# A change to a kernel

A Trainium2 kernel in raw Bass. Each change is traced through the code before it is run; then its result is given, and at the end why.

## The inputs

From the reference program:

~~~python
kernel_name = 'mk_xattn_ffn_d1_seqx_r8_09ea27'
~~~

The reference program's inputs, by name, type and shape:

~~~text
x: float32 [16, 64, 256]
ctx_2048: float32 [16, 64, 256]
L0_xattn_w: float32 [256]
L0_xattn_u: float32 [256]
L0_ffn_gate_w: float32 [256, 32]
L0_ffn_w_gate: float32 [32, 256, 96]
L0_ffn_w_up: float32 [32, 256, 96]
L0_ffn_w_down: float32 [32, 96, 256]
~~~

## The kernel

This version passes the check below. Parts that the changes do not touch are left out, as marked.

~~~python
from contextlib import ExitStack
import concourse.bass as bass
from concourse import mybir
F32 = mybir.dt.float32
F32R = mybir.dt.float32r
BF16 = mybir.dt.bfloat16
ALU = mybir.AluOpType
ACT = mybir.ActivationFunctionType
AX = mybir.AxisListType
P = 128
TOP = 8
EPS = 1e-5
START_MAX = -1e38
RESET = -2e38
NO_WEIGHT = -1e4
# ... lines 16 to 26 stand in the diff
        assert self.count - self.entered == self.per_turn, (self.count - self.entered, self.per_turn)
        self.count += (turns - 1) * self.per_turn
        self.turn = None
class Unit:
    def __init__(self, n, tile, tiles, slot, norms, capped):
        self.n, self.tile, self.tiles, self.slot = n, tile, tiles, slot
        self.first_norm, self.second_norm = norms or (None, None)
        self.capped = capped
def program(nc, x, ctx_in, decay, bonus, gate_w, w_gate, w_up, w_down, out):
    NB, S, C = x.shape
    E, _, INTER = w_gate.shape
    T = NB * S
    TILES = T // P
    HALF = T // 2
    HT = TILES // 2
    KT = C // P
    BPT = P // S
    NT = 2
    BK = NT * BPT * KT
    SP1 = S + 1
    CAP = 2 * (T * TOP // E)
    FT = E * INTER // P
    EG = 4
    GT = EG * INTER // P
    GF = EG * INTER
    GROUPS = E // EG
# ... lines 53 to 55 left out
    xt = x.rearrange("b s c -> (b s) c").rearrange("(n p) c -> p n c", p=P)
# ... lines 57 to 61 left out
    with ExitStack() as stack:
        def sb(name, shape, dt=F32):
            return stack.enter_context(nc.sbuf_tensor(name, shape, dt))
        def sem(name):
# ... lines 66 to 71 left out
        expert3 = sb("expert3", [3 * E, E], BF16)
        spread = sb("spread", [3 * E, E, INTER], BF16)
        table_in, table_out = sb("table_in", [P, 1]), sb("table_out", [P, 1])
        neg_half = sb("neg_half", [P, HT])
        decay_sb = sb("decay_sb", [P, KT])
        bonus_sb = sb("bonus_sb", [P, KT])
        decays = sb("decays", [P, BK, SP1])
        gate_sb = sb("gate_sb", [P, KT, E])
        gate_hi = sb("gate_hi", [P, KT, E], F32R)
        gate_lo = sb("gate_lo", [P, KT, E], F32R)
        x_sb = sb("x_sb", [P, TILES, C])
# ... lines 83 to 87 left out
        route = sb("route", [3 * E, T], BF16)
        counts = sb("counts", [P, E])
        def sets(name, shape, dt=F32):
            return [sb(f"{name}{i}", shape(n), dt) for i, n in enumerate((NT, NT, 1))]
        PAIRS = BPT * KT
# ... lines 93 to 95 left out
        kpad, vpad, opad, ev2 = (sets(name, lambda n: [P, n * PAIRS, SP1]) for name in ("kpad", "vpad", "opad", "ev2"))
        diffs = sets("diffs", lambda n: [P, 2, n * PAIRS, S])
        expo = sets("expo", lambda n: [P, 4, n * PAIRS, SP1])
        fact = expo[0:2] + [sb("fact2", [P, 4, PAIRS, SP1])]
        state = sets("state", lambda n: [P, 2, n * PAIRS, SP1])
        mixed = sets("mixed", lambda n: [P, KT * n * P])
        def route_sets(name, shape, dt=F32):
            return [sb(f"{name}{i}", shape(n), dt) for i, n in enumerate((HT, 1))]
        expd, replaced, rank, wts, rest = (
            route_sets(name, lambda n: [P, n, E]) for name in ("expd", "replaced", "rank", "wts", "rest"))
        top, neg_max = route_sets("top", lambda n: [P, n, TOP]), route_sets("neg_max", lambda n: [P, n])
        top_sum = route_sets("top_sum", lambda n: [P, 2, n])
        mask = route_sets("mask", lambda n: [P, n, E], BF16)
        parts = route_sets("parts", lambda n: [P, n, 3 * E], BF16)
# ... lines 110 to 120 left out
        bank = [stack.enter_context(nc.psum_tensor(f"bank{i}", [P, 512], F32)) for i in range(8)]
# ... lines 122 to 126 left out
        logits_ps = [bank[4][:, 0:HT * E], bank[7][:, 256:256 + E]]
        ranks_ps = [bank[4][:, 0:(HT + 1) * E], bank[7][:, 288:288 + 2 * E]]
        parts_ps = [bank[4][:, 256:512].bitcast(BF16), bank[7][:, 384:384 + P // 2].bitcast(BF16)]
        out_ps = (bank[5], bank[7])
        x_landed = [sem(f"x_landed{i}") for i in range(3)]
        ctx_landed, tile_landed = sem("ctx_landed"), sem("tile_landed")
        small_landed = sem("small_landed")
        raw_landed = [sem(f"raw_landed{i}") for i in range(2)]
        out_stored = sem("out_stored")
        pool_chain, dve_chain, act_chain = sem("pool_chain"), sem("dve_chain"), sem("act_chain")
        consts_ready, settled, tables_ready = sem("consts_ready"), sem("settled"), sem("tables_ready")
        p_ready, num_ready = sem("p_ready"), sem("num_ready")
        silu_fetched = sem("silu_fetched")
        gate_hi_ready, gate_ready = sem("gate_hi_ready"), sem("gate_ready")
        var_ready, rstd_ready = sem("var_ready"), sem("rstd_ready")
        k_normed, k_turned, v_turned = sem("k_normed"), sem("k_turned"), sem("v_turned")
        k_ready, v_ready, steps_ready = sem("k_ready"), sem("v_ready"), sem("steps_ready")
        den_ready, inv_ready, e2v_ready = sem("den_ready"), sem("inv_ready"), sem("e2v_ready")
        expo_ready, fact_ready, mixed_ready, mixed_turned = sem("expo_ready"), sem("fact_ready"), sem("mixed_ready"), sem("mixed_turned")
        h_normed, h_turned, h_hi_ready, h_lo_ready = sem("h_normed"), sem("h_turned"), sem("h_hi_ready"), sem("h_lo_ready")
        logits_ready, max_ready, expd_ready = sem("logits_ready"), sem("max_ready"), sem("expd_ready")
        mask_ready, ranks_ready, parts_ready, parts_turned, route_ready = sem("mask_ready"), sem("ranks_ready"), sem("parts_ready"), sem("parts_turned"), sem("route_ready")
        ev_ready, h_lo_kept = sem("ev_ready"), sem("h_lo_kept")
        w_hi_ready, w_lo_ready = sem("w_hi_ready"), sem("w_lo_ready")
        w_turned, g_ready, u_ready, down_done = sem("w_turned"), sem("g_ready"), sem("u_ready"), sem("down_done")
        s_ready, t1_ready, t_ready, t_hi_ready, t_lo_ready = sem("s_ready"), sem("t1_ready"), sem("t_ready"), sem("t_hi_ready"), sem("t_lo_ready")
        y_copied = [sem(f"y_copied{k}") for k in range(KT)]
        y_turned, out_ready = sem("y_turned"), sem("out_ready")
        first_units = [Unit(n, NT * n, NT, n, (n, n + 3), False) for n in range(2)]
# ... lines 156 to 165 left out
        STEPS = GROUPS * GT
        TURN_STEPS = 2 * GT
        def raw_parts(slot, part):
            r = raw[slot][:, part, :]
            if part < 2:
                return r.rearrange("p (e k i) -> p k e i", e=EG, k=KT)
            return r
        def split_view(w, slot, part):
            v = w[slot][:, part, :]
            if part < 2:
                return v.rearrange("p (k e i) -> p k e i", e=EG, k=KT)
            return v
        def up_weight(w, slot, part, k, j):
            at = k * GF + j * P
            return w[slot][:, part, at:at + P]
        def down_weight(w, slot, j, m):
            return w[slot][:, 2, j * C:(j + 1) * C].rearrange("p (c k) -> p k c", k=KT)[:, m, :]
# ... lines 183 to 190 stand in the diff
                for part, w in ((0, wg_dram), (1, wu_dram)):
                    sp.dma_start(raw[slot][:, part, :].rearrange("p (e n) -> p e n", e=EG),
                                 w[:, experts, :]).then_inc(raw_landed[slot], 16)
                sp.dma_start(raw[slot][:, 2, :].rearrange("p (n c) -> p n c", n=GT),
                             wd_dram[:, bass.ds(group * GT, GT), :]).then_inc(raw_landed[slot], 16)
            sp.dma_start(ctx_tile[:], ct[:, HT:HT + 1, :]).then_inc(tile_landed, 16)
            load(0, 0)
            load(1, 1)
            def load_context(n):
                sp.wait_ge(v_turned, n)
                sp.dma_start(ctx_tile[:], ct[:, bass.ds(n + 2, 1), :]).then_inc(tile_landed, 16)
            def reload(half, slot, it, group):
                done = it * 6 + (half * GROUPS + slot + 1) * 3
                sp.wait_ge(w_hi_ready, done)
                sp.wait_ge(w_lo_ready, done)
                load(slot, group)
            for half in range(2):
                with sp.Fori(0, TURNS - 1) as it:
                    if half == 0:
                        load_context(it + 3)
                    for slot in range(2):
                        reload(half, slot, it, it * 2 + (2 + slot))
# ... lines 213 to 215 left out
            for quarter in range(4):
                sp.wait_ge(out_ready, quarter + 1)
                tiles = slice(quarter * NT, (quarter + 1) * NT)
                sp.dma_start(ot[:, tiles, :], x1[:, tiles, :]).then_inc(out_stored, 16)
            sp.wait_ge(out_stored, 64)
        @block.gpsimd
        def _(pool):
            pool.sem_inc(t_lo_ready, 1)
            chain = Chain(pool, pool_chain)
# ... lines 225 to 229 left out
            chain.link(pool.memset(earlier[:], 1.0))
            pool.affine_select(out=ident[:], in_=ident[:], compare_op=ALU.not_equal, fill=1.0, base=0,
                               pattern=[[-1, P]], channel_multiplier=1).then_inc(consts_ready, 1)
# ... lines 233 to 236 left out
            for part in range(3):
                chain.link(pool.affine_select(out=expert3[:], in_=expert3[:], compare_op=ALU.not_equal, fill=1.0,
                                              base=-part * E, pattern=[[-1, E]], channel_multiplier=1))
            pool.memset(neg_half[:], -0.5).then_inc(consts_ready, 1)
            def split_low(slot, part, group):
                pool.wait_ge(w_hi_ready, group * 3 + part + 1)
                if not isinstance(group, int) or group >= 2:
                    pool.wait_ge(down_done, (group - 1) * GT + 2)
                pool.tensor_tensor(split_view(wlo, slot, part), raw_parts(slot, part),
                                   split_view(whi, slot, part).bitcast(F32), ALU.subtract).then_inc(w_lo_ready, 1)
            pool.wait_ge(consts_ready, 2)
            def power(u, norm):
                pool.wait_ge(var_ready, norm + 1)
                pool.tensor_tensor(rstd[u.slot][:], var[u.slot][:], neg_half[:, 0:u.tiles], ALU.pow).then_inc(rstd_ready, 1)
            def state_values(u):
                pool.wait_ge(v_ready, u.n + 1)
                pool.wait_ge(steps_ready, u.n + 1)
                pool.tensor_tensor(ev2[u.slot][:], fact[u.slot][:, 3], vpad[u.slot][:], ALU.mult).then_inc(e2v_ready, 1)
            def numerators(u):
                pool.wait_ge(p_ready, u.n + 1)
                num = diffs[u.slot][:, 0]
                chain.link(pool.tensor_tensor(num, fact[u.slot][:, 2, :, 1:], state[u.slot][:, 0, :, 0:S], ALU.mult))
                pool.tensor_tensor(num, num, opad[u.slot][:, :, 1:], ALU.add).then_inc(num_ready, 1)
            def new_values(u):
                pool.wait_ge(fact_ready, u.n + 1)
                pool.tensor_tensor(opad[u.slot][:, :, 1:], fact[u.slot][:, 0, :, 1:], vpad[u.slot][:, :, 1:],
                                   ALU.mult).then_inc(ev_ready, 1)
# ... lines 264 to 266 left out
            for u in (*first_units, early):
                power(u, u.first_norm)
            for u in first_units:
                state_values(u)
                new_values(u)
            for u in first_units:
                numerators(u)
            for part in range(2):
                split_low(0, part, 0)
            for u in first_units:
                power(u, u.second_norm)
            state_values(early)
            new_values(early)
            split_low(0, 2, 0)
            power(early, early.second_norm)
            def product_low(n, k):
                pool.wait_ge(t_hi_ready, n + 2)
                pool.wait_ge(down_done, n + 1)
# ... lines 285 to 294 stand in the diff
                    if ahead == 1 or not final:
                        split_low(ahead % 2, k % GT, it * 2 + (half * GROUPS + ahead))
                    if back and k == 0:
                        keep_low(back)
                    if front and k == 2:
                        state_values(front)
                        new_values(front)
            with pool.Fori(0, TURNS - 1) as it:
                turn(0, it, later(it + 3), later(it + 2))
            turn(0, TURNS - 1, None, later(TURNS + 1))
            with pool.Fori(0, TURNS - 1) as it:
                turn(1, it, None, None)
# ... lines 307 to 312 stand in the diff
            act.dma_start(gate_sb[:], gate_w.rearrange("(p k) e -> p k e", k=KT)).then_inc(small_landed, 16)
            act.wait_ge(small_landed, 48)
            nc.scalar.activation(gate_hi[:], gate_sb[:], ACT.Copy).then_inc(gate_hi_ready, 1)
            act.sem_inc(t_hi_ready, 1)
            act.sem_inc(silu_fetched, 1)
            chain = Chain(act, act_chain)
            def take(u, turned, at, pad, ready):
                act.wait_ge(turned, u.n + 1)
                to = pad[u.slot][:, :, 1:].rearrange("p (b k) s -> p k b s", k=KT)
                fr = at[u.slot][:, 0:KT * u.tiles * P].rearrange("p (k b s) -> p k b s", k=KT, s=S)
                nc.scalar.activation(to, fr, ACT.Copy).then_inc(ready, 1)
            def take_k(u):
                take(u, k_turned if u.slot < 2 else v_turned, k_ps, kpad, k_ready)
# ... lines 326 to 334 stand in the diff
                    last = nc.scalar.activation(kpad[u.slot][:, :, 1:], diffs[u.slot][:, 1], ACT.Ln)
                chain.link(last)
                for u in first_units:
                    inv = kpad[u.slot][:, :, 1:]
                    nc.scalar.activation(inv, inv, ACT.Exp, scale=-1.0).then_inc(inv_ready, 1)
            def spread_experts():
                act.wait_ge(consts_ready, 2)
                nc.scalar.activation(spread[:], expert3[:, :, None].to_broadcast([3 * E, E, INTER]), ACT.Copy).then_inc(tables_ready, 1)
            def take_h(u):
                act.wait_ge(h_turned, u.n + 1)
                cols = u.tiles * P
                fr = h_ps[u.slot][:, 0:KT * cols].rearrange("p (k t) -> p k t", k=KT)
                if u.slot < 2:
                    at = u.tile * P
                    nc.scalar.activation(h_hi[:, :, at:at + cols], fr, ACT.Copy).then_inc(h_hi_ready, 1)
# ... lines 350 to 353 left out
            def route_exps(u):
                act.wait_ge(max_ready, u.n + 1)
                for t in range(u.tiles):
                    last = nc.scalar.activation(expd[u.slot][:, t, :], logits_ps[u.slot][:, t * E:(t + 1) * E], ACT.Exp,
                                                bias=neg_max[u.slot][:, t:t + 1])
                last.then_inc(expd_ready, 1)
            def take_route(u):
                act.wait_ge(parts_turned, u.n + 1)
                cols = u.tiles * P
                fr = parts_ps[u.slot][0:3 * E, 0:cols]
# ... lines 364 to 367 left out
            def split_high(slot, part, group):
# ... lines 369 to 371 left out
                nc.scalar.activation(split_view(whi, slot, part), raw_parts(slot, part), ACT.Copy).then_inc(w_hi_ready, 1)
            for stage in (take_k, take_v):
                for u in first_units:
                    stage(u)
            exps(first_units[0])
            exps(first_units[1])
# ... lines 378 to 383 left out
            for part in (1, 2):
                split_high(0, part, 0)
            for u in first_units:
# ... lines 387 to 397 left out
            def turn(half, it, front, back, routed, first_turn=False, final=False):
                def all_exps():
# ... lines 400 to 403 left out
                    fetch_silu(it * 2)
# ... lines 405 to 408 left out
                if half == 0 and not first_turn:
                    fetch_silu(it * 2 - 1)
                for k in range(TURN_STEPS):
                    step(it * TURN_STEPS + (half * STEPS + k), k, beside.get(k) if half == 0 else None)
# ... lines 413 to 418 left out
                    if ahead == 1 or not final:
                        split_high(ahead % 2, k % GT, it * 2 + (half * GROUPS + ahead))
                    if back and k == TURN_STEPS - 1:
                        take_route(routed)
            def take_y(half):
                act.wait_ge(down_done, (half + 1) * STEPS + 2)
                if half:
                    act.wait_ge(y_turned, 2)
                for q in range(2):
                    cols = slice(q * NT * P, (q + 1) * NT * P)
                    nc.scalar.activation(y_sb[:, 0, cols], y_ps[0][:, cols], ACT.Copy).then_inc(y_copied[0], 1)
            turn(0, 0, later(3), later(2), later_routed(2), first_turn=True)
            with act.Fori(1, TURNS - 1) as it:
                turn(0, it, later(it + 3), later(it + 2), later_routed(it + 2))
            turn(0, TURNS - 1, None, later(TURNS + 1), later_routed(TURNS + 1))
            take_y(0)
            with act.Fori(0, TURNS - 1) as it:
                turn(1, it, None, None, None)
            turn(1, TURNS - 1, None, None, None, final=True)
            take_y(1)
        @block.tensor
        def _(pe):
            def turn_kv(u):
                if u is first_units[0]:
                    pe.wait_ge(consts_ready, 1)
                pe.wait_ge(k_normed, u.n + 1)
                if u.slot < 2:
                    context = ctx_sb[:, u.tile:u.tile + u.tiles, :]
                else:
                    pe.wait_ge(tile_landed, (u.n - 1) * 16)
                    if u is not early:
                        pe.wait_ge(h_normed, u.n)
                    context = ctx_tile[:]
                for to, src, turned in ((k_ps[u.slot], normed[u.slot][:], k_turned), (v_ps[u.slot], context, v_turned)):
                    if turned is v_turned and u.slot < 2:
                        pe.wait_ge(ctx_landed, 16)
                    for t in range(u.tiles):
                        rows = src[:, t, :].rearrange("p (c k) -> p k c", k=KT)
                        for k in range(KT):
                            at = (k * u.tiles + t) * P
                            last = nc.tensor.transpose(to[:, at:at + P], rows[:, k, :], ident[:])
                    last.then_inc(turned, 1)
            def turn_mixed(u):
                pe.wait_ge(mixed_ready, u.n + 1)
                for t in range(u.tiles):
                    for k in range(KT):
                        at = (t * KT + k) * P
                        last = nc.tensor.transpose(mixed_ps[u.slot][:, at:at + P],
                                                   mixed[u.slot][:, (k * u.tiles + t) * P:(k * u.tiles + t + 1) * P], ident[:])
                last.then_inc(mixed_turned, 1)
            def turn_h(u):
# ... lines 470 to 472 left out
                for t in range(u.tiles):
                    rows = normed[u.slot][:, t, :].rearrange("p (c k) -> p k c", k=KT)
                    for k in range(KT):
                        at = (k * u.tiles + t) * P
                        last = nc.tensor.transpose(h_ps[u.slot][:, at:at + P], rows[:, k, :], ident[:])
                last.then_inc(h_turned, 1)
            def logits(u):
                if u is first_routed:
                    pe.wait_ge(gate_ready, 1)
                for t in range(u.tiles):
                    if t % NT == 0:
                        pe.wait_ge(h_hi_ready, u.n + (t // NT + 1 if u is first_routed else 2))
                        pe.wait_ge(h_lo_ready, u.n + (t // NT + 1 if u is first_routed else 2))
                    if u is first_routed:
                        cols = slice((u.tile + t) * P, (u.tile + t + 1) * P)
# ... lines 488 to 491 left out
                    for n, (a, b, k) in enumerate(terms):
                        last = nc.tensor.matmul(logits_ps[u.slot][:, t * E:(t + 1) * E], a[:, k, :], b[:, k, :],
                                                start=(n == 0), stop=(n == len(terms) - 1))
                last.then_inc(logits_ready, 1)
            def ranks(u):
                pe.wait_ge(mask_ready, u.n + 1)
                if u is first_routed:
                    pe.wait_ge(consts_ready, 2)
                to = ranks_ps[u.slot]
                if u.capped:
                    for t in range(u.tiles):
                        for s in range(t + 1):
                            nc.tensor.matmul(to[:, t * E:(t + 1) * E], (earlier if s == t else ones_bf)[:], mask[u.slot][:, s, :],
                                             start=(s == 0), stop=(s == t))
                for s in range(u.tiles):
                    last = nc.tensor.matmul(to[:, u.tiles * E:(u.tiles + 1) * E], ones_bf[:], mask[u.slot][:, s, :],
                                            start=(s == 0), stop=(s == u.tiles - 1))
                last.then_inc(ranks_ready, 1)
            def turn_parts(u):
                pe.wait_ge(parts_ready, u.n + 1)
                to = parts_ps[u.slot]
                for t in range(u.tiles):
                    last = nc.tensor.transpose(to[0:3 * E, t * P:(t + 1) * P], parts[u.slot][:, t, :], ident_bf[:])
                last.then_inc(parts_turned, 1)
            def project(n, half, part, slot, j, odd, group):
                tokens = slice(half * HALF, (half + 1) * HALF)
                ps, ready = ((g_ps[odd], g_ready), (u_ps, u_ready))[part]
                if part == 1:
                    pe.wait_ge(t_ready, n + 1)
                elif not isinstance(n, int) or n >= 2:
                    pe.wait_ge(s_ready, n - 1)
                if j == 0:
                    pe.wait_ge(w_hi_ready, group * 3 + (part + 1))
                    pe.wait_ge(w_lo_ready, group * 3 + (part + 1))
                terms = [(w, h, k) for k in range(KT) for w, h in ((whi, h_hi), (whi, h_lo), (wlo, h_hi))]
                for i, (w, h, k) in enumerate(terms):
                    last = nc.tensor.matmul(ps[:], up_weight(w, slot, part, k, j), h[:, k, tokens],
                                            start=(i == 0), stop=(i == len(terms) - 1))
                last.then_inc(ready, 1)
# ... lines 531 to 547 left out
            def keep_clock(count):
                for i in range(count):
                    nc.tensor.matmul(bank[7][:], zeros_bf[:, 0:P], zeros_bf[:], start=(i == 0), stop=(i == count - 1))
# ... lines 551 to 553 left out
            def turn_output(half):
                if half:
                    pe.wait_ge(out_ready, 2)
                for q in range(2):
                    for k in range(KT):
                        pe.wait_ge(y_copied[k], half * 2 + q + 1)
                    for t in range(NT):
                        for k in range(KT):
                            at, token = (t * KT + k) * P, (q * NT + t) * P
                            last = nc.tensor.transpose(out_ps[q][:, at:at + P], y_sb[:, k, token:token + P], ident[:])
                    last.then_inc(y_turned, 1)
            def turn(half, it, front, back, routed, first_turn=False, last_turn=False):
                for k in range(TURN_STEPS):
                    n = it * TURN_STEPS + (half * STEPS + k)
                    slot, j = k // GT, k % GT
                    final = half == 1 and last_turn and k == TURN_STEPS - 1
                    if final:
                        weights(n, half, it * TURN_STEPS + k)
                    if half or not first_turn or k:
                        project(n, half, 1, slot, j, k % 2, it * 2 + (half * GROUPS + slot))
# ... lines 574 to 580 left out
                    if not final:
                        weights(n, half, it * TURN_STEPS + k)
# ... lines 583 to 592 left out
                    if half == 0 and first_turn and k == 0:
                        keep_clock(5)
                    elif half == 0 and first_turn and k == 1:
                        pass
                    elif k < TURN_STEPS - 1 or not last_turn:
                        project(n + 1, half, 0, (k + 1) // GT % 2, (k + 1) % GT, (k + 1) % 2,
                                it * 2 + (half * GROUPS + (k + 1) // GT))
                    elif half == 0:
                        pe.wait_ge(h_lo_kept, LATER)
                        project(n + 1, 1, 0, 0, 0, 0, GROUPS)
                    if k > 0:
                        down(n - 1, (k - 1) // GT, (k - 1) % GT, (k - 1) % 2, it * 2 + (half * GROUPS + (k - 1) // GT))
                    elif not first_turn:
                        down(n - 1, 1, GT - 1, 1, None)
                    else:
                        if half:
                            turn_output(0)
                        start_sums()
# ... lines 611 to 620 stand in the diff
            keep_clock(21)
            turn_h(first_units[0])
            turn_h(first_units[1])
            keep_clock(7)
            logits(first_routed)
            project(0, 0, 0, 0, 0, 0, 0)
            project(0, 0, 1, 0, 0, 0, 0)
# ... lines 628 to 631 left out
            turn(0, 0, later(3), later(2), later_routed(2), first_turn=True)
            with pe.Fori(1, TURNS - 1) as it:
                turn(0, it, later(it + 3), later(it + 2), later_routed(it + 2))
            turn(0, TURNS - 1, None, later(TURNS + 1), later_routed(TURNS + 1), last_turn=True)
            down(STEPS - 1, 1, GT - 1, 1, None, last_step=True)
            turn(1, 0, None, None, None, first_turn=True)
            with pe.Fori(1, TURNS - 1) as it:
                turn(1, it, None, None, None)
            turn(1, TURNS - 1, None, None, None, last_turn=True)
            down(2 * STEPS - 1, 1, GT - 1, 1, None, last_step=True)
            turn_output(1)
        @block.vector
        def _(dve):
            dve.sem_inc(t1_ready, 1)
            dve.sem_inc(t_ready, 1)
            chain = Chain(dve, dve_chain)
            link = chain.link
            for s in range(3):
# ... lines 650 to 656 stand in the diff
            def settle():
                dve.sem_inc(settled, 1)
            def link_settled(instruction):
                chain.link(instruction)
                settle()
            def norm_stats(u, src):
                for t in range(u.tiles):
                    last = nc.vector.bn_stats(stats[u.slot][:, t, :], src[:, u.tile + t, :])
                link_settled(last)
                for t in range(u.tiles):
                    last = nc.vector.bn_aggr(mv[u.slot][:, t, :], stats[u.slot][:, t, :])
                link(last)
                nc.vector.tensor_scalar(var[u.slot][:], mv[u.slot][:, :, 1], EPS, None, ALU.add).then_inc(var_ready, 1)
            def norm_apply(u, src, ready, norm):
                dve.wait_ge(rstd_ready, norm + 1)
                for t in range(u.tiles):
                    last = nc.vector.tensor_scalar(normed[u.slot][:, t, :], src[:, u.tile + t, :], mv[u.slot][:, t, 0:1],
# ... lines 674 to 680 stand in the diff
            def tables():
                dve.wait_ge(small_landed, 48)
                dve.wait_ge(gate_hi_ready, 1)
                nc.vector.tensor_tensor(gate_lo[:], gate_sb[:], gate_hi[:].bitcast(F32), ALU.subtract).then_inc(gate_ready, 1)
                by = decays[:].rearrange("p (b k) s -> p b k s", k=KT)
                for k in range(KT):
                    nc.vector.tensor_scalar(by[:, :, k, 1:], by[:, :, k, 1:], decay_sb[:, k:k + 1], None, ALU.add)
# ... lines 688 to 722 stand in the diff
                _, a2, a, _ = (fact[u.slot][:, q] for q in range(4))
                num = diffs[u.slot][:, 0]
                dve.wait_ge(e2v_ready, u.n + 1)
                scan = nc.vector.tensor_tensor_scan(flat(state[u.slot][:, 0]), flat(a2), flat(ev2[u.slot][:]), 0.0, ALU.mult, ALU.add)
                if u.slot < 2:
                    scan.then_inc(p_ready, 1)
# ... lines 729 to 749 stand in the diff
                    y = mixed_ps[u.slot][:, t * C:(t + 1) * C].rearrange("p (k c) -> p c k", k=KT)
                    last = nc.vector.tensor_tensor(x1[:, u.tile + t, :].rearrange("p (c k) -> p c k", k=KT),
                                                   x_sb[:, u.tile + t, :].rearrange("p (c k) -> p c k", k=KT), y,
                                                   ALU.subtract if u.slot < 2 else ALU.add)
                link_settled(last)
                norm_stats(u, x1)
            def norm_h(u):
                norm_apply(u, x1, h_normed, u.second_norm)
            def h_low(u):
                dve.wait_ge(h_hi_ready, u.n + 1)
                cols = slice(u.tile * P, (u.tile + u.tiles) * P) if u.slot < 2 else None
                fr = h_ps[u.slot][:, 0:KT * u.tiles * P].rearrange("p (k t) -> p k t", k=KT)
                hi, lo = (h_hi[:, :, cols], h_lo[:, :, cols]) if u.slot < 2 else (tile_hi[:], tile_lo[:])
                nc.vector.tensor_tensor(lo, fr, hi.bitcast(F32), ALU.subtract).then_inc(h_lo_ready, 1)
            def largest(u):
                dve.wait_ge(logits_ready, u.n + 1)
                n = slice(0, u.tiles)
                lg = logits_ps[u.slot][:, 0:u.tiles * E].rearrange("p (n e) -> p n e", e=E)
                nc.vector.tensor_reduce(neg_max[u.slot][:, n], lg, AX.X, ALU.max, negate=True).then_inc(max_ready, 1)
            def choose(u):
                dve.wait_ge(expd_ready, u.n + 1)
                settle()
                n = slice(0, u.tiles)
                for t in range(u.tiles):
                    last = nc.vector.max(top[u.slot][:, t, :], expd[u.slot][:, t, :])
                link_settled(last)
                for t in range(u.tiles):
                    nc.vector.match_replace(out=replaced[u.slot][:, t, :], in_to_replace=top[u.slot][:, t, :],
                                            in_values=expd[u.slot][:, t, :], imm_value=-1.0)
                link(nc.vector.reduce_sum(top_sum[u.slot][:, 0, n], top[u.slot][:, n, :], AX.X))
                nc.vector.reciprocal(top_sum[u.slot][:, 1, n], top_sum[u.slot][:, 0, n])
                nc.vector.tensor_scalar(mask[u.slot][:, n, :], replaced[u.slot][:, n, :], 0.0, None, ALU.is_lt).then_inc(mask_ready, 1)
                dve.wait_ge(mask_ready, u.n + 1)
                for t in range(u.tiles):
                    last = nc.vector.scalar_tensor_tensor(out=wts[u.slot][:, t, :], in0=expd[u.slot][:, t, :],
                                                          scalar=top_sum[u.slot][:, 1, t:t + 1], in1=mask[u.slot][:, t, :],
# ... lines 786 to 792 stand in the diff
                        last = nc.vector.tensor_tensor(rank[s][:, t, :], ranks_ps[s][:, t * E:(t + 1) * E], counts[:], ALU.add)
# ... lines 794 to 805 stand in the diff
            tables()
            for u in first_units:
# ... lines 808 to 819 stand in the diff
            state_q(early)
            for u in first_units:
                h_low(u)
            invert(early)
            largest(first_routed)
            state_p(early)
            choose(first_routed)
            weigh(first_routed)
            mix(early)
            def step(n, k):
# ... lines 830 to 832 left out
                nc.vector.tensor_tensor(t1_sb[:], w_ps[:], s_sb[:], ALU.mult).then_inc(t1_ready, 1)
# ... lines 834 to 837 left out
                nc.vector.tensor_tensor(t_sb[:], u_ps[:], t1_sb[:], ALU.mult).then_inc(t_ready, 1)
            def turn(half, it, front, back, routed, first_turn=False):
                beside = {0: [(stats_x, front), (h_low, back), (norm_x, front)],
                          1: [(largest, routed), (exponents, front)], 2: [(choose, routed), (state_q, front)],
                          3: [(invert, front), (state_p, front)], 4: [(mix, front), (weigh, routed)], 5: [(add_mixed, front), (norm_h, front)]}
                if first_turn:
                    beside[0] = [(add_mixed, early), (norm_h, early)] + beside[0]
                for k in range(TURN_STEPS):
                    step(it * TURN_STEPS + (half * STEPS + k), k)
                    for stage, u in beside.get(k, []):
                        if u:
                            stage(u)
            LINKS = 22
            def take_y(half):
                dve.wait_ge(down_done, (half + 1) * STEPS + 2)
                if half:
                    dve.wait_ge(y_turned, 2)
                for q in range(2):
                    cols = slice(q * NT * P, (q + 1) * NT * P)
                    nc.vector.tensor_copy(y_sb[:, 1, cols], y_ps[1][:, cols]).then_inc(y_copied[1], 1)
            def add_output(half):
                for q in range(2):
                    dve.wait_ge(y_turned, half * 2 + q + 1)
                    for t in range(NT):
                        y = out_ps[q][:, t * C:(t + 1) * C].rearrange("p (k c) -> p c k", k=KT)
                        rows = x1[:, half * HT + q * NT + t, :].rearrange("p (c k) -> p c k", k=KT)
                        last = nc.vector.tensor_tensor(rows, rows, y, ALU.add)
                    last.then_inc(out_ready, 1)
            turn(0, 0, later(3), later(2), later_routed(2), first_turn=True)
            with dve.Fori(0, TURNS - 2) as again:
                chain.enter(again, LINKS)
                turn(0, again + 1, later(again + 4), later(again + 3), later_routed(again + 3))
            chain.leave(TURNS - 2)
            turn(0, TURNS - 1, None, later(TURNS + 1), later_routed(TURNS + 1))
            take_y(0)
            turn(1, 0, None, None, None)
            add_output(0)
            with dve.Fori(1, TURNS) as it:
                turn(1, it, None, None, None)
            dve.wait_ge(t_hi_ready, 2 * STEPS + 1)
            dve.wait_ge(t_lo_ready, 2 * STEPS)
            dve.wait_ge(down_done, 2 * STEPS)
            nc.vector.tensor_tensor(t_lo[1][:], t_sb[:], t_hi[1][:].bitcast(F32), ALU.subtract).then_inc(t_lo_ready, 1)
# ... lines 881 to 884 left out
def kernel(**inputs):
# ... lines 886 to 891 left out
    for name in _INS:
        a = _np.ascontiguousarray(inputs[name])
        arrays[f"in_{name}_dram"] = a
        args.append(nc.dram_tensor(f"in_{name}_dram", a.shape, _mybir.dt.from_np(a.dtype), kind="ExternalInput").ap())
    for i, (shape, dtype) in enumerate(_OUTS):
        dt = _mybir.dt.from_np(_np.dtype(dtype))
        args.append(nc.dram_tensor(f"out_{i}_dram", shape, dt, kind="ExternalOutput").ap())
# ... lines 899 to 902 left out
~~~

## The check

Each version is built for the chip and then run in the instruction-level simulator with its race detector on. The run must end, and the outputs must be finite and agree with the reference within bounds. A version can fail by a data race, a semaphore race, a deadlock, NaN or inf, wrong values, a read of memory that it has not written, or a refusal by the build. The simulator fills memory that was never written with NaN and refuses most reads of bytes that still belong to an earlier tile. The race detector takes semaphore waits and drains, with what follows from them, as order. Queue order serves between TensorE's matmuls and transposes, except in the row-tile case below; on another engine it does not order a compute instruction's write after an earlier compute instruction's read, whatever the distance. It also counts as data races, when nothing orders them, two engines on one PSUM bank and 32-partition quadrant, reads included; two matmuls from different row tiles of one tiling mode into one bank and quadrant; and two Pool instructions in which different Q7 cores both read or both write the same 16 partitions, the cores being counted from each operand's start partition. A wait on an engine's compute instruction covers its earlier compute instructions. Most reads of SBUF or PSUM bytes last written under another tensor's name are refused, padding included.

## Change 1, to the kernel above

~~~diff
--- before.py
+++ after.py
@@ -16,11 +16,14 @@
 class Chain:
     def __init__(self, engine, sem):
         self.engine, self.sem, self.count, self.turn = engine, sem, 0, None
-    def link(self, instruction):
+    def add(self, instruction):
         self.count += 1
         instruction.then_inc(self.sem, 1)
-        at = self.count if self.turn is None else self.turn * self.per_turn + self.count
-        self.engine.wait_ge(self.sem, at)
+        return self.count if self.turn is None else self.turn * self.per_turn + self.count
+    def wait(self, value):
+        self.engine.wait_ge(self.sem, value)
+    def link(self, instruction):
+        self.wait(self.add(instruction))
     def enter(self, turn, per_turn):
         self.turn, self.per_turn, self.entered = turn, per_turn, self.count
     def leave(self, turns):
@@ -183,8 +186,8 @@
         block = stack.enter_context(nc.Block())
         @block.sync
         def _(sp):
-            for u in first_units:
-                sp.dma_start(x_sb[:, u.tile:u.tile + NT, :], xt[:, u.tile:u.tile + NT, :]).then_inc(x_landed[u.n], 16)
+            sp.dma_start(x_sb[:, 0:1, :], xt[:, 0:1, :]).then_inc(x_landed[0], 16)
+            sp.dma_start(x_sb[:, NT:2 * NT, :], xt[:, NT:2 * NT, :]).then_inc(x_landed[1], 16)
             sp.dma_start(x_sb[:, HT:, :], xt[:, HT:, :]).then_inc(x_landed[2], 16)
             def load(slot, group):
                 experts = bass.ds(group * EG, EG)
@@ -285,10 +288,10 @@
                 pool.tensor_tensor(t_lo[k % 2][:], t_sb[:], t_hi[k % 2][:].bitcast(F32), ALU.subtract).then_inc(t_lo_ready, 1)
             def turn(half, it, front, back, final=False):
                 for k in range(TURN_STEPS):
+                    if not final or k < TURN_STEPS - 1:
+                        product_low(it * TURN_STEPS + (half * STEPS + k), k)
                     if front and k == 0:
                         power(front, front.first_norm)
-                    if not final or k < TURN_STEPS - 1:
-                        product_low(it * TURN_STEPS + (half * STEPS + k), k)
                     if front and k == 5:
                         power(front, front.second_norm)
                     ahead = k // GT + 1
@@ -307,6 +310,7 @@
             turn(1, TURNS - 1, None, None, final=True)
         @block.scalar
         def _(act):
+            act.dma_start(x_sb[:, 1:NT, :], xt[:, 1:NT, :]).then_inc(x_landed[0], 16)
             act.dma_start(ctx_sb[:], ct[:, 0:HT, :]).then_inc(ctx_landed, 16)
             act.dma_start(decay_sb[:], decay.rearrange("(p k) -> p k", k=KT)).then_inc(small_landed, 16)
             act.dma_start(bonus_sb[:], bonus.rearrange("(p k) -> p k", k=KT)).then_inc(small_landed, 16)
@@ -326,9 +330,17 @@
             def take_v(u):
                 take(u, v_turned, v_ps, vpad, v_ready)
             def exps(u):
-                act.wait_ge(expo_ready, u.n + 1)
                 for pair, ready in ((1, steps_ready), (0, fact_ready)):
-                    nc.scalar.activation(fact[u.slot][:, pair::2], expo[u.slot][:, pair::2], ACT.Exp).then_inc(ready, 1)
+                    sign = 1.0
+                    if u.slot < 2:
+                        act.wait_ge(expo_ready, u.n * 2 + 2 - pair)
+                        if pair == 0:
+                            sign = -1.0
+                            nc.scalar.activation(expo[u.slot][:, 0, :, 1:], diffs[u.slot][:, 0], ACT.Relu, scale=-1.0)
+                            chain.link(nc.scalar.activation(expo[u.slot][:, 2, :, 1:], diffs[u.slot][:, 0], ACT.Relu))
+                    elif pair:
+                        act.wait_ge(expo_ready, u.n + 3)
+                    nc.scalar.activation(fact[u.slot][:, pair::2], expo[u.slot][:, pair::2], ACT.Exp, scale=sign).then_inc(ready, 1)
             def invert():
                 for u in first_units:
                     act.wait_ge(den_ready, u.n + 1)
@@ -611,10 +623,12 @@
                     if back and k == 0 and not first_turn:
                         turn_h(back)
             pe.sem_inc(down_done, 2)
+            pe.wait_ge(consts_ready, 1)
+            keep_clock(10)
             for u in (*first_units, early):
                 turn_kv(u)
             pe.wait_ge(inv_ready, 1)
-            keep_clock(8)
+            keep_clock(4)
             turn_mixed(first_units[0])
             keep_clock(6)
             turn_mixed(first_units[1])
@@ -650,7 +664,7 @@
                 nc.vector.memset(kpad[s][:, :, 0:1], START_MAX)
                 nc.vector.memset(vpad[s][:, :, 0:1], 0.0)
                 for q in range(4):
-                    nc.vector.memset(expo[s][:, q, :, 0:1], NO_WEIGHT)
+                    nc.vector.memset(expo[s][:, q, :, 0:1], -NO_WEIGHT if s < 2 and q % 2 == 0 else NO_WEIGHT)
             nc.vector.memset(counts[:], 0.0)
             nc.vector.memset(table_in[:], 0.0)
             link(nc.vector.memset(decays[:], 0.0))
@@ -674,7 +688,7 @@
                                                    rstd[u.slot][:, t:t + 1], ALU.subtract, ALU.mult)
                 last.then_inc(ready, 1)
             def stats_x(u):
-                dve.wait_ge(x_landed[u.slot], 16)
+                dve.wait_ge(x_landed[u.slot], 32 if u.slot == 0 else 16)
                 norm_stats(u, x_sb)
             def norm_x(u):
                 norm_apply(u, x_sb, k_normed, u.first_norm)
@@ -688,35 +702,56 @@
                 link(nc.vector.memset(decays[:, :, 0:1], RESET))
             def flat(a):
                 return a.rearrange("p b s -> p (b s)")
+            def clamp(u, pair):
+                first, second = slice(pair.start, pair.stop), slice(pair.start + 2, pair.stop + 2)
+                nc.vector.tensor_scalar(expo[u.slot][:, first, :, 1:], diffs[u.slot][:, pair], 0.0, None, ALU.min)
+                nc.vector.tensor_scalar(expo[u.slot][:, second, :, 1:], diffs[u.slot][:, pair], -1.0, 0.0,
+                                        ALU.mult, ALU.min).then_inc(expo_ready, 1)
             def exponents(u):
                 dve.wait_ge(k_ready, u.n + 1)
                 bk = u.tiles * BPT * KT
                 k_, o_ = kpad[u.slot][:], opad[u.slot][:]
                 link(nc.vector.tensor_tensor_scan(flat(o_), flat(decays[:, 0:bk, :]), flat(k_), 0.0, ALU.add, ALU.max))
-                for k in range(KT):
-                    now = k_.rearrange("p (b k) s -> p b k s", k=KT)[:, :, k, 1:]
-                    was = o_.rearrange("p (b k) s -> p b k s", k=KT)[:, :, k, 0:S]
-                    d = diffs[u.slot][:].rearrange("p q (b k) s -> p q b k s", k=KT)
-                    nc.vector.scalar_tensor_tensor(out=d[:, 0, :, k, :], in0=now, scalar=bonus_sb[:, k:k + 1], in1=was,
-                                                   op0=ALU.add, op1=ALU.subtract)
-                    last = nc.vector.scalar_tensor_tensor(out=d[:, 1, :, k, :], in0=was, scalar=decay_sb[:, k:k + 1], in1=now,
-                                                          op0=ALU.add, op1=ALU.subtract)
-                link(last)
-                nc.vector.tensor_scalar(expo[u.slot][:, 0:2, :, 1:], diffs[u.slot][:], 0.0, None, ALU.min)
-                nc.vector.tensor_scalar(expo[u.slot][:, 2:4, :, 1:], diffs[u.slot][:], -1.0, 0.0,
-                                        ALU.mult, ALU.min).then_inc(expo_ready, 1)
-            def state_q(u):
-                dve.wait_ge(steps_ready, u.n + 1)
-                e, a2, a, e2 = (fact[u.slot][:, q] for q in range(4))
-                den = diffs[u.slot][:, 1]
-                link(nc.vector.tensor_tensor_scan(flat(state[u.slot][:, 1]), flat(a2), flat(e2), 0.0, ALU.mult, ALU.add))
-                dve.wait_ge(fact_ready, u.n + 1)
-                link(nc.vector.tensor_tensor(den, a[:, :, 1:], state[u.slot][:, 1, :, 0:S], ALU.mult))
-                last = nc.vector.tensor_tensor(den, den, e[:, :, 1:], ALU.add)
-                if u.slot < 2:
-                    last.then_inc(den_ready, 1)
-                else:
+                for pair in (1, 0):
+                    for k in range(KT):
+                        now = k_.rearrange("p (b k) s -> p b k s", k=KT)[:, :, k, 1:]
+                        was = o_.rearrange("p (b k) s -> p b k s", k=KT)[:, :, k, 0:S]
+                        d = diffs[u.slot][:, pair].rearrange("p (b k) s -> p b k s", k=KT)[:, :, k, :]
+                        if pair:
+                            last = nc.vector.scalar_tensor_tensor(out=d, in0=was, scalar=decay_sb[:, k:k + 1], in1=now,
+                                                                  op0=ALU.add, op1=ALU.subtract)
+                        else:
+                            last = nc.vector.scalar_tensor_tensor(out=d, in0=now, scalar=bonus_sb[:, k:k + 1], in1=was,
+                                                                  op0=ALU.add, op1=ALU.subtract)
+                    if u.slot == 2:
+                        continue
+                    if pair:
+                        link(last)
+                        clamp(u, slice(1, 2))
+                    else:
+                        last.then_inc(expo_ready, 1)
+                if u.slot == 2:
                     link(last)
+                    clamp(u, slice(0, 2))
+            def state_q(*units):
+                done = []
+                for u in units:
+                    dve.wait_ge(steps_ready, u.n + 1)
+                    done.append(chain.add(nc.vector.tensor_tensor_scan(
+                        flat(state[u.slot][:, 1]), flat(fact[u.slot][:, 1]), flat(fact[u.slot][:, 3]), 0.0, ALU.mult, ALU.add)))
+                for i, u in enumerate(units):
+                    dve.wait_ge(fact_ready, u.n + 1)
+                    chain.wait(done[i])
+                    done[i] = chain.add(nc.vector.tensor_tensor(diffs[u.slot][:, 1], fact[u.slot][:, 2, :, 1:],
+                                                                state[u.slot][:, 1, :, 0:S], ALU.mult))
+                for i, u in enumerate(units):
+                    den = diffs[u.slot][:, 1]
+                    chain.wait(done[i])
+                    last = nc.vector.tensor_tensor(den, den, fact[u.slot][:, 0, :, 1:], ALU.add)
+                    if u.slot < 2:
+                        last.then_inc(den_ready, 1)
+                    else:
+                        link(last)
             def invert(u):
                 nc.vector.reciprocal(diffs[u.slot][:, 1], diffs[u.slot][:, 1])
             def state_p(u):
@@ -729,21 +764,30 @@
                     return
                 link(scan)
                 link(nc.vector.tensor_tensor(num, a[:, :, 1:], state[u.slot][:, 0, :, 0:S], ALU.mult))
-            def mix(u):
-                num, den = (diffs[u.slot][:, q] for q in range(2))
-                if u.slot == 2:
-                    dve.wait_ge(ev_ready, u.n + 1)
-                    link(nc.vector.tensor_tensor(num, num, opad[u.slot][:, :, 1:], ALU.add))
-                else:
-                    dve.wait_ge(inv_ready, u.n + 1)
-                    r, near = kpad[u.slot][:, :, 1:], vpad[u.slot][:, :, 1:]
-                    link(nc.vector.tensor_tensor(near, den, r, ALU.mult))
-                    link(nc.vector.scalar_tensor_tensor(out=den, in0=near, scalar=2.0, in1=r, op0=ALU.subtract, op1=ALU.mult))
+            def mix(*units):
+                done = []
+                for u in units:
+                    num, den = (diffs[u.slot][:, q] for q in range(2))
+                    if u.slot == 2:
+                        dve.wait_ge(ev_ready, u.n + 1)
+                        done.append(chain.add(nc.vector.tensor_tensor(num, num, opad[u.slot][:, :, 1:], ALU.add)))
+                    else:
+                        dve.wait_ge(inv_ready, u.n + 1)
+                        done.append(chain.add(nc.vector.tensor_tensor(vpad[u.slot][:, :, 1:], den, kpad[u.slot][:, :, 1:], ALU.mult)))
+                for i, u in enumerate(units):
+                    if u.slot < 2:
+                        chain.wait(done[i])
+                        done[i] = chain.add(nc.vector.scalar_tensor_tensor(
+                            out=diffs[u.slot][:, 1], in0=vpad[u.slot][:, :, 1:], scalar=2.0, in1=kpad[u.slot][:, :, 1:],
+                            op0=ALU.subtract, op1=ALU.mult))
                 by_token = lambda v: v.rearrange("p (b k) s -> p b k s", k=KT)
-                y = mixed[u.slot][:].rearrange("p (k b s) -> p b k s", k=KT, s=S)
-                if u.slot < 2:
-                    dve.wait_ge(num_ready, u.n + 1)
-                nc.vector.tensor_tensor(y, by_token(num), by_token(den), ALU.mult).then_inc(mixed_ready, 1)
+                for i, u in enumerate(units):
+                    num, den = (diffs[u.slot][:, q] for q in range(2))
+                    y = mixed[u.slot][:].rearrange("p (k b s) -> p b k s", k=KT, s=S)
+                    if u.slot < 2:
+                        dve.wait_ge(num_ready, u.n + 1)
+                    chain.wait(done[i])
+                    nc.vector.tensor_tensor(y, by_token(num), by_token(den), ALU.mult).then_inc(mixed_ready, 1)
             def add_mixed(u):
                 dve.wait_ge(mixed_turned, u.n + 1)
                 for t in range(u.tiles):
@@ -786,7 +830,8 @@
                                                           op0=ALU.mult, op1=ALU.mult)
                 link(last)
             def weigh(u):
-                dve.wait_ge(ranks_ready, u.n + 1)
+                if u.capped:
+                    dve.wait_ge(ranks_ready, u.n + 1)
                 s, n = u.slot, slice(0, u.tiles)
                 if u.capped:
                     for t in range(u.tiles):
@@ -794,12 +839,17 @@
                     link(last)
                     link(nc.vector.scalar_tensor_tensor(out=wts[s][:, n, :], in0=rank[s][:, n, :], scalar=float(CAP),
                                                         in1=wts[s][:, n, :], op0=ALU.is_lt, op1=ALU.mult))
-                link(nc.vector.tensor_tensor(counts[:], counts[:], ranks_ps[s][:, u.tiles * E:(u.tiles + 1) * E], ALU.add))
+                count = lambda: nc.vector.tensor_tensor(counts[:], counts[:], ranks_ps[s][:, u.tiles * E:(u.tiles + 1) * E], ALU.add)
+                if u.capped:
+                    link(count())
                 part = [parts[s][:, n, i * E:(i + 1) * E] for i in range(3)]
                 link(nc.vector.tensor_copy(part[0], wts[s][:, n, :]))
                 link(nc.vector.tensor_tensor(rest[s][:, n, :], wts[s][:, n, :], part[0], ALU.subtract))
                 link(nc.vector.tensor_copy(part[1], rest[s][:, n, :]))
                 nc.vector.tensor_tensor(part[2], rest[s][:, n, :], part[1], ALU.subtract).then_inc(parts_ready, 1)
+                if not u.capped:
+                    dve.wait_ge(ranks_ready, u.n + 1)
+                    link(count())
             for stage in (stats_x, norm_x):
                 for u in first_units:
                     stage(u)
@@ -808,12 +858,11 @@
                 exponents(u)
             stats_x(early)
             norm_x(early)
-            for stage in (state_q, state_p):
-                for u in first_units:
-                    stage(u)
+            state_q(*first_units)
+            for u in first_units:
+                state_p(u)
             exponents(early)
-            for u in first_units:
-                mix(u)
+            mix(*first_units)
             for stage in (add_mixed, norm_h):
                 for u in first_units:
                     stage(u)
~~~

### Trace

1. Hunks in order.
- `Chain`: `link` is split into `add` and `wait`.
- sync: `x_sb` tile 0 alone on `x_landed[0]`, tiles 2-3 on `x_landed[1]`.
- gpsimd `turn`: `product_low` moves ahead of `power`.
- scalar: a DMA of `x_sb` tile 1 on `x_landed[0]`. `exps` gets two Relu passes into `expo` for slots 0 and 1, and new `expo_ready` counts.
- tensor: `keep_clock(10)` after `consts_ready` 1, and 8 becomes 4 later. Both write bank 7.
- vector: the column 0 sign in `expo`; a wait of 32 in `stats_x`; `clamp` and a split `exponents`.
- vector: `state_q(*units)` and `mix(*units)` are interleaved over `diffs`, `state`, `vpad`, `kpad`, `mixed`.
- vector `weigh`: uncapped units count from `ranks_ps` (bank 4) after `parts_ready`.
- vector start: the calls follow the new forms.

2. Chain values. For `state_q(u0, u1)` with count c, the scans take c+1 and c+2, the multiplies c+3 and c+4. Each wait names its own producer's value, and only DVE increments `dve_chain`. The loop constant `LINKS = 22` must still hold. Per turn, `exponents` makes 2 before and 2 after; `state_q` slot 2 makes 3 and 3 (add, add, link); `mix` slot 2 makes 1 and 1; capped `weigh` makes 6 and 6. The constant stands.

3. `x_landed[0]`: 16 from sync and 16 from scalar, with DVE waiting for 32. Only both complete transfers reach 32. Tiles 0, 1, 2-3 and the upper half are all loaded.

4. `product_low` before `power`. Can it deadlock against `norm_x(front)`? At k=0 it waits for `t_hi_ready` n+2 and `down_done` n+1. The `t_ready` of step n comes from DVE's `step` at k=0, issued before `stats_x` and the `rstd_ready` wait. `down_done` starts at 2, so n+1 asks for an earlier product. No printed wait leads back to the front unit's `power`.

5. `expo_ready` counts. Unit 0 gives 1 (clamp of pair 1) and 2 (difference 0), unit 1 gives 3 and 4, `early` with n=2 gives 5, and n=3 gives 6. ACT waits `u.n*2+2-pair`: 1, 2, 3, 4. Slot 2 waits n+3: 5, 6. These agree.

6. Values in `exps`. For d = -3, `expo[0]` is Relu(3) = 3 and Exp with scale -1 gives exp(-3) = exp(min(d,0)). `expo[2]` is 0, giving 1. Column 0 is +1e4 for even q, and exp(-1e4) is 0 as before. The second Relu is chained and its wait covers the first. Pool overwrites `diffs[:,0]` only after `p_ready`, which follows DVE's `fact_ready` wait in `state_q`, and so the Relu reads. Pool's write of `opad` waits for `fact_ready`, behind the `expo_ready` of the last difference read.

7. `keep_clock(10)` reads `zeros_bf` much earlier. Its memset is in left-out lines, so nothing can be settled on it.

8. `mix(*first_units)` reorders waits. Previously `mix(u0)` ended with `dve.wait_ge(num_ready, 1)` before `mix(u1)` wrote `vpad[1]`. Now DVE issues the `vpad[0]` write after `inv_ready` 1, then the `vpad[1]` write after `inv_ready` 2, and `num_ready` comes only in the last loop. Who else touches `vpad[1]`? Pool's order is `state_values(u0)`, `new_values(u0)`, `state_values(u1)`, `new_values(u1)`, then `numerators`. `new_values(u1)` reads `vpad[u.slot][:, :, 1:]` and increments `ev_ready`.

9. Is that read ordered before DVE's write by another route? `state_p(u1)` waits `e2v_ready` 2, set by `state_values(u1)`; this covers `new_values(u0)` but precedes `new_values(u1)`. `inv_ready` 2 comes from ACT `invert`, which waits only for `den_ready`, a DVE increment, and for its own chain. `exponents(early)` waits `k_ready` 3, which rests on ACT `take_k`, PE `turn_kv`, `k_normed` and the first norms' `rstd_ready`; Pool's `power` calls for those precede `state_values(u0)`. `ev_ready` is awaited in print only in the slot 2 branch. The first wait that covers `new_values(u1)` is `num_ready` 1, now behind the write. Pool's read of `vpad[1]` and DVE's write of it are therefore unordered on the printed lines. The old order closed this through `mix(u0)`.

10. `vpad[0]` is safe by `e2v_ready` 2. `diffs[:,1]` is rewritten after `chain.wait(done[i])`, and ACT's Ln read of it precedes `inv_ready`. `mixed` is written after `num_ready` and the chain wait.

11. `weigh` for uncapped units. `parts_ready` is incremented before `count()` reads `ranks_ps[0]`, bank 4 columns from 128. PE's `turn_parts` waits only for `parts_ready` and writes `parts_ps[0]`, bank 4 columns from 256, partitions 0 to 3E-1. The old code linked the count before the parts, so `parts_ready` covered that read. Now a bank 4 read on DVE can meet a bank 4 write on PE in the same quadrants. The Trainium skill's PSUM page says that two engines on one bank and quadrant collide even at disjoint columns. The place of this `turn_parts` in PE's program is left out, so a wait there might cover it; the function itself has no other.

12. Weighing. The semaphore values, chain counts and arithmetic close. Two orderings were lost: `vpad[1]` between Pool and DVE, which comes first and depends on no loop, and bank 4 between DVE's count and PE's transposes. Both are forecast as data races under the detector even if the timing happens to keep them apart. No wrong count or cycle was found that would stop the run earlier.

Verdict before the run: it fails with a data race (chance of passing: 7 in 100).

### Result

The version failed with a data race.

~~~text
RaceCondition: Single-core race (core 0)
WRITE(vpad1) without proper synchronization with prior op READ(vpad1) which is Pool instruction #25, but this WRITE is only synchronized with Pool instructions through #24.
Prior Instruction I-243 :  PL TensorTensor wait:S[fact_ready]>=2 out=[dt.float32@opad1_set+1:[[520, 128], [65, 8], [1, 64]]] in=[dt.float32@expo1_set+1:[[2080, 128], [65, 8], [1, 64]], dt.float32@vpad1_set+1:[[520, 128], [65, 8], [1, 64]]] op=AluOpType.mult  update:S[ev_ready]++1
Current Instruction I-2508 : DVE TensorTensor wait:S[inv_ready]>=2 out=[dt.float32@vpad1_set+1:[[520, 128], [65, 8], [1, 64]]] in=[dt.float32@diffs1_set+512:[[1024, 128], [1, 512]], dt.float32@kpad1_set+1:[[520, 128], [65, 8], [1, 64]]] op=AluOpType.mult  update:S[dve_chain]++1
~~~

## Trying a fix

Step 9 found this fault: Pool #25, I-243, is `new_values(u1)` reading `vpad1`; DVE's I-2508 writes it after `inv_ready` 2, covered only through #24. `ev_ready` 2 supplies the edge without undoing the interleaved `mix`. Step 11's exposure, in bank 4, gets its count back under `parts_ready`.

~~~diff
--- before.py
+++ after.py
@@ -774,4 +774,5 @@
                     else:
                         dve.wait_ge(inv_ready, u.n + 1)
+                        dve.wait_ge(ev_ready, u.n + 1)
                         done.append(chain.add(nc.vector.tensor_tensor(vpad[u.slot][:, :, 1:], den, kpad[u.slot][:, :, 1:], ALU.mult)))
                 for i, u in enumerate(units):
@@ -847,8 +848,8 @@
                 link(nc.vector.tensor_tensor(rest[s][:, n, :], wts[s][:, n, :], part[0], ALU.subtract))
                 link(nc.vector.tensor_copy(part[1], rest[s][:, n, :]))
-                nc.vector.tensor_tensor(part[2], rest[s][:, n, :], part[1], ALU.subtract).then_inc(parts_ready, 1)
                 if not u.capped:
                     dve.wait_ge(ranks_ready, u.n + 1)
                     link(count())
+                nc.vector.tensor_tensor(part[2], rest[s][:, n, :], part[1], ALU.subtract).then_inc(parts_ready, 1)
             for stage in (stats_x, norm_x):
                 for u in first_units:
~~~

`ev_ready` 1 and 2 come from `new_values` of the two first units, which wait only for `fact_ready`, so the added waits order the `vpad` writes and close no cycle. The uncapped count keeps its one link, `LINKS = 22` stands, and `parts_ready` now follows the bank 4 read. No memory is added. The remaining risk is a second fault hidden behind the first, such as `zeros_bf` read early or a hazard in left-out lines. Chance of passing: 85 in 100.

The patched version passed the check.

The run confirms that the `ev_ready` waits clear the reported race; the patched version was not run on a chip. This is a cure and keeps the interleaved `mix`. `ev_ready` 1 is more than needed, since `e2v_ready` 2 covers `vpad[0]`. Moving `count()` gives up publishing uncapped parts before `ranks_ready`. No run tested that hunk alone, so its need is not proven. It still leaves three part operations ahead of that wait.

## Why change 1 failed

The deciding rule comes from the check and the message: a wait on an engine's compute instruction covers its earlier compute instructions, not later ones. In the kernel before the change the same write was safe: `mix(u0)` ended with a wait for `num_ready` 1, set by `numerators(u0)`, which Pool issues after `new_values(u1)`.

The Trainium skill's architecture page calls unsynced access to one memory a real hazard. If DVE won, `opad[1]` would be wrong. Yet DVE's write also follows den, Ln and Exp work after the `fact_ready` that releases Pool, so whether a chip loses this race is unsettled and not run.

The trace in hindsight. Steps 8 and 9 decided it and hold: the moved `num_ready` 1 wait, and `e2v_ready` 2 reaching only `state_values(u1)`. The `expo_ready` values 1 to 6, the six `weigh` links and the chain values recount correctly.

Step 7 rested on left-out lines for `zeros_bf`. The patched version leaves `keep_clock(10)` as it was and passed, so that call was no fault under the check. Step 11's exposure, in bank 4, depended on the left-out place of `turn_parts`. The first run stopped at another race, and the patched version moved `count()` ahead of `parts_ready`, so no run settled whether the changed order would have failed.

To carry over. When a per-unit stage is interleaved across units, list the waits that ended one unit's stage and check which of the next unit's writes they covered. A wait on another engine's earlier instruction does not cover the read issued just after it.
